# Layer-1 numerator channel sums moved partly to exact bf16 thirds, with a new TensorE unit order and contiguous statistics loads

A Trainium2 kernel in raw Bass, reviewed for correctness before it was run.

## The reference

~~~python
import numpy as np
import jax
import jax.numpy as jnp
def _softmax(x, axis=-1):
    return jax.nn.softmax(x, axis=axis)
def _gelu(x):
    return jax.nn.gelu(x, approximate=True)
def _silu(x):
    return jax.nn.silu(x)
def _sigmoid(x):
    return jax.nn.sigmoid(x)
def _layernorm(x, axis=-1, eps=1e-5):
    m = jnp.mean(x, axis=axis, keepdims=True)
    v = jnp.var(x, axis=axis, keepdims=True)
    return (x - m) / jnp.sqrt(v + eps)
def _scatter_add(tgt, idx, src, axis=0):
    return tgt.at[idx].add(src)
def _segment_sum(src, seg, n):
    return jax.ops.segment_sum(src, seg, n)
kernel_name = 'mk_conv_preact_d2_conv_nhwc384_e450c2'
def setup_inputs(seed: int = 0):
    np.random.seed(seed)
    _w = jnp.asarray
    def _rec_inputs():
        import jax
        import jax.numpy as jnp
        _gk = jax.random.key(seed)
        x = 0.0001064 + 1 * jax.random.normal(jax.random.fold_in(_gk, 1), (2, 256, 256, 384), jnp.float32)
        return x
    x = _rec_inputs()
    def _L0_conv_setup():
        import jax, jax.numpy as jnp
        import numpy as np
        WINDOW = (1, 5, 20)
        FILL = 1.0
        def box_sum(x, axis, w):
            if w == 1:
                return x
            lo = w // 2
            hi = w - lo - 1
            xm = jnp.moveaxis(x, axis, -1)
            shp = xm.shape
            xr = xm.reshape(-1, 1, shp[-1])
            k = jnp.ones((1, 1, w), x.dtype)
            y = jax.lax.conv_general_dilated(xr, k, window_strides=(1,), padding=[(lo, hi)])
            return jnp.moveaxis(y.reshape(shp), -1, axis)
        key = jax.random.key(seed)
        x = jax.random.normal(key, (2, 256, 256, 384), dtype=jnp.float32)
        return {'x': x}
    _L0_conv_all = _L0_conv_setup()
    _L0_conv_in = {k: v for k, v in _L0_conv_all.items() if k in ()}
    del _L0_conv_all
    def _L1_conv_setup():
        import jax, jax.numpy as jnp
        import numpy as np
        WINDOW = (1, 5, 20)
        FILL = 1.0
        def box_sum(x, axis, w):
            if w == 1:
                return x
            lo = w // 2
            hi = w - lo - 1
            xm = jnp.moveaxis(x, axis, -1)
            shp = xm.shape
            xr = xm.reshape(-1, 1, shp[-1])
            k = jnp.ones((1, 1, w), x.dtype)
            y = jax.lax.conv_general_dilated(xr, k, window_strides=(1,), padding=[(lo, hi)])
            return jnp.moveaxis(y.reshape(shp), -1, axis)
        key = jax.random.key(seed)
        x = jax.random.normal(key, (2, 256, 256, 384), dtype=jnp.float32)
        return {'x': x}
    _L1_conv_all = _L1_conv_setup()
    _L1_conv_in = {k: v for k, v in _L1_conv_all.items() if k in ()}
    del _L1_conv_all
    return {
        "x": x,
    }
def reference(x):
    import jax
    import jax.numpy as jnp
    def _L0_conv_ref(x):
        import jax, jax.numpy as jnp
        import numpy as np
        WINDOW = (1, 5, 20)
        FILL = 1.0
        def box_sum(x, axis, w):
            if w == 1:
                return x
            lo = w // 2
            hi = w - lo - 1
            xm = jnp.moveaxis(x, axis, -1)
            shp = xm.shape
            xr = xm.reshape(-1, 1, shp[-1])
            k = jnp.ones((1, 1, w), x.dtype)
            y = jax.lax.conv_general_dilated(xr, k, window_strides=(1,), padding=[(lo, hi)])
            return jnp.moveaxis(y.reshape(shp), -1, axis)
        w0, w1, w2 = WINDOW
        s = box_sum(box_sum(x, 1, w0), 2, w1)
        num = box_sum(s * s, 3, w2)
        d = box_sum(box_sum(box_sum(x * x, 1, w0), 2, w1), 3, w2)
        c0 = box_sum(jnp.ones((x.shape[1],), x.dtype), 0, w0)
        c1 = box_sum(jnp.ones((x.shape[2],), x.dtype), 0, w1)
        norm = c0[:, None] * c1[None, :]
        denum = d * norm[None, :, :, None]
        return jnp.nan_to_num(num / denum, nan=FILL)
    def _L1_conv_ref(x):
        import jax, jax.numpy as jnp
        import numpy as np
        WINDOW = (1, 5, 20)
        FILL = 1.0
        def box_sum(x, axis, w):
            if w == 1:
                return x
            lo = w // 2
            hi = w - lo - 1
            xm = jnp.moveaxis(x, axis, -1)
            shp = xm.shape
            xr = xm.reshape(-1, 1, shp[-1])
            k = jnp.ones((1, 1, w), x.dtype)
            y = jax.lax.conv_general_dilated(xr, k, window_strides=(1,), padding=[(lo, hi)])
            return jnp.moveaxis(y.reshape(shp), -1, axis)
        w0, w1, w2 = WINDOW
        s = box_sum(box_sum(x, 1, w0), 2, w1)
        num = box_sum(s * s, 3, w2)
        d = box_sum(box_sum(box_sum(x * x, 1, w0), 2, w1), 3, w2)
        c0 = box_sum(jnp.ones((x.shape[1],), x.dtype), 0, w0)
        c1 = box_sum(jnp.ones((x.shape[2],), x.dtype), 0, w1)
        norm = c0[:, None] * c1[None, :]
        denum = d * norm[None, :, :, None]
        return jnp.nan_to_num(num / denum, nan=FILL)
    def _gn(v, G=32, eps=1e-5):
        B_, H_, W_, C_ = v.shape
        g = v.reshape(B_, H_, W_, G, C_ // G)
        m = jnp.mean(g, axis=(1, 2, 4), keepdims=True)
        s = jnp.var(g, axis=(1, 2, 4), keepdims=True)
        return ((g - m) / jnp.sqrt(s + eps)).reshape(v.shape)
    def _ln_c(v, eps=1e-6):
        m = jnp.mean(v, axis=-1, keepdims=True)
        s = jnp.var(v, axis=-1, keepdims=True)
        return (v - m) / jnp.sqrt(s + eps)
    def _ln_t(v, eps=1e-5):
        m = jnp.mean(v, axis=-1, keepdims=True)
        s = jnp.var(v, axis=-1, keepdims=True)
        return (v - m) / jnp.sqrt(s + eps)
    def _to_tokens(v):
        B_, H_, W_, C_ = v.shape
        return v.reshape(B_, H_ * W_, C_)
    def _from_tokens(t, like):
        return t.reshape(like.shape)
    x = x + _L0_conv_ref(_gn(x))
    x = x + _L1_conv_ref(_gn(x))
    return x
_drawn_inputs = setup_inputs
def setup_inputs(seed=0):
    import zlib
    import numpy as np
    out = dict(_drawn_inputs(seed))
    spreads = {}
    factors = {}
    for name, (base, spread) in spreads.items():
        noise = np.random.default_rng([zlib.crc32(name.encode()), seed]).standard_normal(out[name].shape)
        drawn = base * np.exp(spread * noise) if base else spread * noise
        out[name] = jnp.asarray(drawn.astype(out[name].dtype))
    for name, factor in factors.items():
        out[name] = (out[name] * factor).astype(out[name].dtype)
    return out
~~~

## The kernel before

This version passed the check below.

Parts that the change does not touch are left out, as marked.

~~~python
from contextlib import ExitStack
import concourse.bass as bass
from concourse import mybir
from concourse.alu_op_type import AluOpType as ALU
F32 = mybir.dt.float32
BF16 = mybir.dt.bfloat16
ACT = mybir.ActivationFunctionType
P = 128
GROUPS = 32
EPS = 1e-5
W_BOX = 5
C_BOX = 20
C_LO = C_BOX // 2
C_HI = C_BOX - C_LO - 1
TILE_ROWS = 8
PAIRS = TILE_ROWS // 2
BODY = 2 * PAIRS
TINY = 2.0 ** -100
LN_SCALE = 2.0 ** 38
VAR_SCALE = 2.0 ** -40
LN2 = 0.6931471805599453
LN_TABLES = "natural_log_exp_and_others"
def top_half(tile):
    return tile[:].bitcast(BF16).rearrange("p k (n two) -> p k n two", two=2)[:, :, :, 1]
def similarity_layers_kernel(nc, x, out):
    B, H, W, C = x.shape
    HALVES = W // P
    KB = C // P
    CG = C // GROUPS
    SEGS = TILE_ROWS * HALVES
    PSEG = 2 * HALVES
    UNITS = 2 * KB
    TILES = H // TILE_ROWS
    NPAIR = H // 2
    LAYERS = 2
    PHASES = [(layer, b) for layer in range(LAYERS) for b in range(B)]
    NP_ = len(PHASES)
    assert W == 2 * P and C == 3 * P and TILES % 4 == 0 and B == 2 and TILES >= 8
    SPLIT = TILES // 2
    CUT = GROUPS // 2
    MID = SPLIT // 2
    UPFRONT = 2
    BESIDE = TILES - UPFRONT
    BESIDE_SPLIT = (SPLIT - UPFRONT) // 2
    BESIDE_END = BESIDE // 2
    REACH = W_BOX // 2
    WN = P + REACH
    HALF_COL = [0, P - REACH]
    c_span = [(max(0, P * k - C_HI), min(C, P * (k + 1) + C_LO)) for k in range(KB)]
    THIRDS_FROM = 1
    def tiles_of(t, b):
        return t[b].rearrange("h (j p) c -> p (h j) c", p=P)
    source = [x, out]
    target = [out, out]
    with ExitStack() as ctx:
        def sb(name, shape, dt=F32):
            return ctx.enter_context(nc.sbuf_tensor(name, shape, dt))
        def sem(name):
            return ctx.enter_context(nc.semaphore(name))
        x_both = sb("x_both", [P, 2 * SEGS, C])
        y_both = sb("y_both", [P, 2 * SEGS, C])
        x_in = [x_both[:, i * SEGS:(i + 1) * SEGS, :] for i in range(2)]
        y_out = [y_both[:, i * SEGS:(i + 1) * SEGS, :] for i in range(2)]
        stat_tiles = [x_in[0], x_in[1], y_out[0], y_out[1]]
        stat_pairs = [x_both, y_both]
        centred = [sb(f"centred{i}", [P, PSEG, C]) for i in range(2)]
        square = [sb(f"square{i}", [P, PSEG, C]) for i in range(2)]
        sT = [sb(f"sT{i}", [P, KB, 2 * W]) for i in range(2)]
        tT = [sb(f"tT{i}", [P, KB, 2 * W]) for i in range(2)]
        recip = [sb(f"recip{i}", [P, PSEG, C]) for i in range(2)]
        with nc.sbuf_tensor("beside", [P, SEGS, C], F32) as beside:
            pass
        top = [sb(f"top{i}", [P, KB, 2 * W], BF16) for i in range(2)]
        mid = [sb(f"mid{i}", [P, KB, 2 * W]) for i in range(2)]
        low = [sb(f"low{i}", [P, KB, 2 * W], BF16) for i in range(2)]
        out_stats = sb("out_stats", [P, GROUPS, SPLIT * 6])
        beside_stats = sb("beside_stats", [P, GROUPS, SPLIT * 6])
        lane_mv = [sb(f"lane_mv{b}", [P, 2, GROUPS, 2]) for b in range(B)]
        stat_tmp = sb("stat_tmp", [P, 5, GROUPS])
        stat_two = sb("stat_two", [P, 3, 2, GROUPS])
        rstd_row = sb("rstd_row", [P, C])
        mean_row = [sb(f"mean_row{i}", [P, C]) for i in range(2)]
        rstd_col = [sb(f"rstd_col{i}", [P, KB]) for i in range(NP_)]
        rvar_col = [sb(f"rvar_col{i}", [P, KB]) for i in range(NP_)]
        band_w = sb("band_w", [P, HALVES, WN])
        band_wc = sb("band_wc", [P, HALVES, WN])
        band_c = [sb(f"band_c{k}", [P, c_span[k][1] - c_span[k][0]]) for k in range(KB)]
        band_b = [sb(f"band_b{k}", [P, c_span[k][1] - c_span[k][0]], BF16) for k in range(KB)]
        band_n = [sb(f"band_n{k}", [P, c_span[k][1] - c_span[k][0]]) for k in range(KB)]
        identity = sb("identity", [P, P])
        over_p = sb("over_p", [P, P])
        bias_ln = sb("bias_ln", [P, 1])
        bias_exp = sb("bias_exp", [P, 1])
        bias_var = sb("bias_var", [P, 1])
        bias_rstd = sb("bias_rstd", [P, 1])
        width_ps = [ctx.enter_context(nc.psum_tensor(f"width_ps{i}", [P, 2 * W], F32)) for i in range(2)]
        den_ps = [ctx.enter_context(nc.psum_tensor(f"den_ps{i}", [P, 2, 512], F32)) for i in range(2)]
        num_ps = ctx.enter_context(nc.psum_tensor("num_ps", [P, 2, 512], F32))
        mean_ps = den_ps[1][:, 0, 0:GROUPS]
        var_ps = den_ps[1][:, 1, C:C + GROUPS]
        root_ps = den_ps[1][:, 1, 0:C]
        in_landed = [sem(f"in_landed{i}") for i in range(4)]
        out_added = [sem(f"out_added{i}") for i in range(2)]
        out_landed = [sem(f"out_landed{i}") for i in range(2)]
        ones_set = sem("ones_set")
        bands_cut = sem("bands_cut")
        bands_ready = sem("bands_ready")
        constants_ready = sem("constants_ready")
        pool_chain = sem("pool_chain")
        beside_landed = sem("beside_landed")
        beside_done = sem("beside_done")
        tile_measured = sem("tile_measured")
        rows_centred = sem("rows_centred")
        rows_squared = sem("rows_squared")
        width_done = sem("width_done")
        width_taken = sem("width_taken")
        mid_cut = sem("mid_cut")
        low_cut = sem("low_cut")
        den_done = sem("den_done")
        num_done = sem("num_done")
        log_done = sem("log_done")
        recip_done = sem("recip_done")
        den_used = sem("den_used")
        num_used = sem("num_used")
        near_done = sem("near_done")
        rows_out = sem("rows_out")
        stats_done = sem("stats_done")
        dve_chain = sem("dve_chain")
        means_asked = sem("means_asked")
        means_given = sem("means_given")
        log_asked = sem("log_asked")
        log_given = sem("log_given")
        mean_ready = sem("mean_ready")
        params_ready = sem("params_ready")
        def thirds_before(ph, p):
            return (ph - THIRDS_FROM) * NPAIR + p
        def pairs_before(ph):
            return ph * NPAIR
        def in_phase(ph, p):
            return (ph + 1, p - NPAIR) if isinstance(p, int) and p >= NPAIR else (ph, p)
        def is_opening(ph, p, n):
            return ph == 0 and isinstance(p, int) and p < n
        def looped(eng, n, body, peeled, cuts=()):
            calls = {at: call for at, call in cuts}
            starts = sorted({0, n} | set(calls) | {p for p in peeled} | {p + 1 for p in peeled if p + 1 < n})
            for lo, hi in zip(starts, starts[1:]):
                if calls.get(lo) is not None:
                    calls[lo]()
                if lo in peeled:
                    body(lo, lo)
                elif hi > lo:
                    with eng.Fori(lo, hi) as i:
                        body(i, lo)
        def finish_pair(ph):
            return BESIDE_END * BODY + PAIRS if ph == 0 else 2 * BODY
        chunk = GROUPS // PAIRS
        with nc.Block() as block:
            @block.sync
            def _(sp):
                view = tiles_of(x, 0)
                def measure_loads(i, lo):
                    for s in range(4):
                        if lo > 0 and s % 2 == 0:
                            sp.wait_ge(tile_measured, i * 2 + s // 2 - 1)
                        if lo == TILES // 4 - 1 and s >= 2:
                            continue
                        sp.dma_start(stat_tiles[s][:], view[:, bass.ds((i * 4 + s) * SEGS, SEGS), :]
                                     ).then_inc(in_landed[s], 16)
                looped(sp, TILES // 4, measure_loads, [0, TILES // 4 - 1])
                for part in range(2):
                    cs = slice(part * CUT * CG, (part + 1) * CUT * CG)
                    sp.dma_start(y_both[:, :, cs], view[:, (TILES - 2) * SEGS:TILES * SEGS, cs]
                                 ).then_inc(in_landed[2 + part], 16)
                for s in range(2):
                    sp.wait_ge(tile_measured, TILES // 2 - 1)
                    sp.dma_start(x_in[s][:], tiles_of(x, 0)[:, s * SEGS:(s + 1) * SEGS, :]
                                 ).then_inc(in_landed[s], 16)
                def load_beside(n):
                    sp.dma_start(beside[:], tiles_of(x, 1)[:, bass.ds((UPFRONT + n) * SEGS, SEGS), :]
                                 ).then_inc(beside_landed, 16)
                for s in range(UPFRONT):
                    sp.wait_ge(means_asked, 1)
                    sp.dma_start(y_out[s][:], tiles_of(x, 1)[:, s * SEGS:(s + 1) * SEGS, :]
                                 ).then_inc(in_landed[2 + s], 16)
                    if s == 0:
                        load_beside(0)
                sp.wait_ge(beside_done, 3)
                load_beside(1)
                for ph, (layer, b) in enumerate(PHASES):
# ... lines 190 to 192 left out
                    def move_tiles(i, lo):
                        last = lo == bodies - 1
                        for s in range(2):
                            m = i * 2 + s
                            if layer == 0:
                                sp.wait_ge(rows_out, pairs_before(ph) + (m + 1) * PAIRS)
                            elif not (last and ph + 1 == NP_):
                                sp.wait_ge(rows_centred, pairs_before(ph) + (m + 1) * PAIRS)
                            if not last:
                                sp.dma_start(x_in[s][:], src[:, bass.ds((m + 2) * SEGS, SEGS), :]
                                             ).then_inc(in_landed[s], 16)
                            elif ph + 1 < NP_:
                                nl, nb = PHASES[ph + 1]
                                if nl > 0:
                                    for o in range(2):
                                        sp.wait_ge(out_landed[o], 16 * (TILES // 2) * (nb + 1))
                                sp.dma_start(x_in[s][:], tiles_of(source[nl], nb)[:, s * SEGS:(s + 1) * SEGS, :]
                                             ).then_inc(in_landed[s], 16)
# ... lines 211 to 213 left out
                            if ph == 0 and lo < BESIDE_END - 1:
                                sp.wait_ge(beside_done, (m + 2) * 3)
                                load_beside(m + 2)
                    looped(sp, bodies, move_tiles, [bodies - 1], [(BESIDE_END - 1, None)] if ph == 0 else [])
                for s in range(2):
                    sp.wait_ge(out_landed[s], 16 * (TILES // 2) * B)
                    sp.wait_ge(out_added[s], 16 * PAIRS * (TILES // 2) * B)
            def loads_before(ph):
                return TILES // 4 + ph * (TILES // 2)
            @block.gpsimd
            def _(pool):
                pool.wait_ge(ones_set, 1)
                cuts = 0
                for j in range(HALVES):
                    for band in (band_w, band_wc):
# ... lines 229 to 232 left out
                        cuts += 1
                        pool.wait_ge(pool_chain, cuts)
                        nc.gpsimd.affine_select(out=band[:, j, :], in_=band[:, j, :], compare_op=ALU.is_ge, fill=0.0,
                                                base=REACH - off, pattern=[[-1, WN]], channel_multiplier=1
                                                ).then_inc(bands_cut, 1)
                for k in range(KB):
                    lo, hi = c_span[k]
                    n = hi - lo
                    nc.gpsimd.affine_select(out=band_c[k][:], in_=band_c[k][:], compare_op=ALU.is_ge, fill=0.0,
                                            base=lo - P * k + C_HI, pattern=[[1, n]], channel_multiplier=-1
                                            ).then_inc(pool_chain, 1)
                    cuts += 1
                    pool.wait_ge(pool_chain, cuts)
                    nc.gpsimd.affine_select(out=band_c[k][:], in_=band_c[k][:], compare_op=ALU.is_ge, fill=0.0,
                                            base=P * k + C_LO - lo, pattern=[[-1, n]], channel_multiplier=1
                                            ).then_inc(bands_cut, 1)
                nc.gpsimd.affine_select(out=identity[:], in_=identity[:], compare_op=ALU.is_equal, fill=0.0, base=0,
                                        pattern=[[1, P]], channel_multiplier=-1).then_inc(bands_cut, 1)
                def centre(ph, p, i, e):
                    slot, g = e // PAIRS, e % PAIRS
                    if isinstance(p, int) and p == 0:
                        pool.wait_ge(mean_ready, ph + 1)
                    if g == 0:
                        pool.wait_ge(in_landed[slot], (loads_before(ph) + i + 1) * 16)
                    if not (ph == 0 and isinstance(p, int) and p < 2):
                        pool.wait_ge(width_done, (ph * NPAIR + p - 1) * UNITS)
                    nc.gpsimd.tensor_tensor(centred[e % 2][:], x_in[slot][:, g * PSEG:(g + 1) * PSEG, :],
                                            mean_row[ph % 2][:].unsqueeze(1).to_broadcast([P, PSEG, C]),
                                            ALU.subtract).then_inc(rows_centred, 1)
                def add_ratio(ph, p, i, e):
                    slot, g = e // PAIRS, e % PAIRS
                    pool.wait_ge(num_used, (ph * NPAIR + p + 1) * 2)
                    if PHASES[ph][0] > 0:
                        nc.gpsimd.dma_start(tiles_of(out, PHASES[ph][1])[:, bass.ds(p * PSEG, PSEG), :],
                                            y_out[slot][:, g * PSEG:(g + 1) * PSEG, :], accum_op=ALU.add
                                            ).then_inc(out_added[slot], 16)
                        return
                    nc.gpsimd.tensor_tensor(y_out[slot][:, g * PSEG:(g + 1) * PSEG, :],
                                            x_in[slot][:, g * PSEG:(g + 1) * PSEG, :],
                                            y_out[slot][:, g * PSEG:(g + 1) * PSEG, :],
                                            ALU.subtract).then_inc(rows_out, 1)
                def cut_low(ph, p, par):
                    pool.wait_ge(mid_cut, (thirds_before(ph, p) + 1) * KB)
                    nc.gpsimd.tensor_tensor(low[par][:], mid[par][:], top_half(mid[par]), ALU.subtract
                                            ).then_inc(low_cut, 1)
                centre(0, 0, 0, 0)
                pool.wait_ge(params_ready, 1)
                centre(0, 1, 0, 1)
                for ph in range(NP_):
                    def tiles(i, lo):
                        first, last = lo == 0, lo == NPAIR // BODY - 1
                        for e in range(BODY):
                            p = i * BODY + e
                            ph1, p1 = in_phase(ph, NPAIR if last and e == BODY - 1 else p + 1)
                            cuts = THIRDS_FROM <= ph1 < NP_
                            if last and e + 2 >= BODY:
                                if ph + 1 < NP_:
                                    centre(ph + 1, e + 2 - BODY, 0, e + 2 - BODY)
                            else:
                                centre(ph, p + 2, i + (e + 2) // BODY, (e + 2) % BODY)
                            if e > 0:
                                add_ratio(ph, p - 1, i, e - 1)
                            elif not first:
                                add_ratio(ph, p - 1, i - 1, BODY - 1)
                            elif ph > 0:
                                add_ratio(ph - 1, NPAIR - 1, TILES // 2 - 1, BODY - 1)
                            if cuts:
                                cut_low(ph1, p1, (e + 1) % 2)
                    looped(pool, NPAIR // BODY, tiles, [0, NPAIR // BODY - 1])
                add_ratio(NP_ - 1, NPAIR - 1, TILES // 2 - 1, BODY - 1)
            @block.scalar
            def _(act):
                act.preload_act_table_set(LN_TABLES)
                act.wait_ge(constants_ready, 1)
                def finish_logs(ph):
                    n = ph + 1
# ... lines 309 to 314 left out
                def squares(ph, p, par, half):
                    if half == 0:
                        act.wait_ge(rows_centred, ph * NPAIR + p + 1)
                        if not is_opening(ph, p, 2):
                            act.wait_ge(width_done, (ph * NPAIR + p - 2) * UNITS + KB)
                    h = slice(2 * half, 2 * half + 2)
                    nc.scalar.activation(square[par][:, h, :], centred[par][:, h, :], ACT.Square
                                         ).then_inc(rows_squared, 1)
                def take(ph, p, par, k, is_t):
                    u = k if is_t else KB + k
                    if is_t and k == 0 and isinstance(p, int) and p == 0:
                        act.wait_ge(params_ready, ph + 1)
                    if k == 0 and not is_opening(ph, p, 2):
                        act.wait_ge(den_done if is_t else num_done, (ph * NPAIR + p - 1) * 2)
                    act.wait_ge(width_done, (ph * NPAIR + p) * UNITS + u + 1)
                    src = width_ps[u % 2][:]
                    if is_t:
                        kept = top[par] if ph >= THIRDS_FROM else tT[par]
                        nc.scalar.activation(kept[:, k, :], src, ACT.Copy, scale=rvar_col[ph][:, k:k + 1]
                                             ).then_inc(width_taken, 1)
                    else:
                        nc.scalar.activation(sT[par][:, k, :], src, ACT.Square, scale=rstd_col[ph][:, k:k + 1]
                                             ).then_inc(width_taken, 1)
                def logs(ph, p, par, h):
                    if not is_opening(ph, p, 2):
# ... lines 340 to 381 left out
            def _(pe):
                pe.wait_ge(bands_ready, 1)
                pe.wait_ge(constants_ready, 1)
                def finish_part(ph, part):
                    pe.wait_ge(means_asked, 3 * ph + part)
                    if part < 3:
                        for half in range(2):
                            last = nc.tensor.matmul((mean_ps, var_ps)[part - 1], over_p[:],
                                                    stat_two[:, 2 * (part - 1), half, :],
                                                    start=(half == 0), stop=(half == 1))
                    else:
                        for k in range(KB):
                            last = nc.tensor.transpose(root_ps[:, P * k:P * (k + 1)],
                                                       rstd_row[:, P * k:P * (k + 1)], identity[:])
                    last.then_inc(means_given, 1)
                def width_unit(ph, p, par, k, is_t):
                    u, pair = (k if is_t else KB + k), ph * NPAIR + p
                    if k == 0 and is_t:
                        pe.wait_ge(rows_squared, (pair + 1) * 2)
                    if k == 0 and not is_t:
                        pe.wait_ge(rows_centred, pair + 1)
                    if not (is_opening(ph, p, 1) and u < 2):
                        pe.wait_ge(width_taken, pair * UNITS + u - 1)
                    if ph >= THIRDS_FROM and 2 <= u < 5:
                        pe.wait_ge(mid_cut, thirds_before(ph, p) * KB + u - 1)
                    data = square[par] if is_t else centred[par]
                    band = band_wc if is_t else band_w
                    bank = width_ps[u % 2]
                    for r in range(2):
                        for j in range(HALVES):
                            at = r * W + HALF_COL[j]
                            last = nc.tensor.matmul(bank[:, at:at + WN], data[:, r * 2 + j, P * k:P * (k + 1)],
                                                    band[:, j, :], start=(r == 0 and j == 0),
                                                    stop=(r == 1 and j == 1), skip_group_check=True)
                    last.then_inc(width_done, 1)
                def channel_unit(ph, p, par, i, is_num):
                    pair, h = ph * NPAIR + p, i // 2
                    if i == 0:
                        pe.wait_ge(width_taken, pair * UNITS + (UNITS if is_num else KB))
                        if not is_num and ph >= THIRDS_FROM:
                            pe.wait_ge(mid_cut, (thirds_before(ph, p) + 1) * KB)
                    if is_num:
                        bank, data = num_ps[:, i % 2, :], sT[par]
                        if i % 2 == 0 and not (is_opening(ph, p, 1) and h == 0):
                            pe.wait_ge(num_used, pair * 2 + h)
                    else:
                        bank, data = den_ps[h][:, i % 2, :], tT[par]
                        if i % 2 == 0 and not is_opening(ph, p, 1):
                            pe.wait_ge(den_used, pair * 2 + h - 1)
                    at = (i // 2) * W + (i % 2) * P
                    if is_num or ph < THIRDS_FROM:
                        for k in range(KB):
                            lo, hi = c_span[k]
                            band = band_n if is_num and PHASES[ph][0] > 0 else band_c
                            last = nc.tensor.matmul(bank[:, lo:hi], data[:, k, at:at + P], band[k][:],
                                                    start=(k == 0), stop=(k == KB - 1), skip_group_check=True)
                    else:
                        thirds = (top[par], top_half(mid[par]), low[par])
                        for n, k in [(n, k) for k in range(KB) for n in range(2)] + [(2, k) for k in range(KB)]:
                            if i == 0 and n == 2 and k == 0:
                                pe.wait_ge(low_cut, thirds_before(ph, p) + 1)
                            lo, hi = c_span[k]
                            last = nc.tensor.matmul(bank[:, lo:hi], thirds[n][:, k, at:at + P], band_b[k][:],
                                                    start=(n == 0 and k == 0), stop=(n == 2 and k == KB - 1),
                                                    skip_group_check=True)
                    if i % 2 == 1:
                        last.then_inc(num_done if is_num else den_done, 1)
                def step(ph, p, par):
                    ph1, p1 = in_phase(ph, p + 1)
                    finishing = ph + 1 < NP_ and isinstance(p, int) and p == finish_pair(ph)
                    for what in ("F1", "D0", "D1", "T0", "F2", "N0", "T1", "F3", "N1", "T2", "D2", "D3", "S0", "S1",
                                 "N2", "S2", "N3"):
                        n = int(what[1])
                        if what[0] == "F":
                            if finishing:
                                finish_part(ph + 1, n)
                        elif what[0] in "DN":
                            if what == "D2" and finishing:
                                pe.wait_ge(params_ready, ph + 2)
                            channel_unit(ph, p, par, n, what[0] == "N")
                        elif ph1 < NP_:
                            width_unit(ph1, p1, 1 - par, n, int(what[0] == "T"))
                for part in (1, 2):
                    finish_part(0, part)
                width_unit(0, 0, 0, 0, 1)
                finish_part(0, 3)
                for u in range(1, UNITS):
                    width_unit(0, 0, 0, u % KB, int(u < KB))
                pe.wait_ge(params_ready, 1)
                for ph in range(NP_):
                    def pairs(i, lo):
                        step(ph, i * 2, 0)
                        step(ph, i * 2 + 1, 1)
                    looped(pe, NPAIR // 2, pairs,
                           [0, NPAIR // 2 - 1] + ([finish_pair(ph) // 2] if ph + 1 < NP_ else []))
            @block.vector
            def _(dve):
                links = [0]
                def link(instruction):
                    links[0] += 1
                    instruction.then_inc(dve_chain, 1)
                    dve.wait_ge(dve_chain, links[0])
                for j in range(HALVES):
                    nc.vector.memset(band_w[:, j, :], 1.0)
                    nc.vector.memset(band_wc[:, j, :], float(W_BOX))
                for k in range(KB):
                    nc.vector.memset(band_c[k][:], 1.0)
                nc.vector.memset(identity[:], 1.0).then_inc(ones_set, 1)
                nc.vector.memset(over_p[:], 0.5 / P)
# ... lines 491 to 494 left out
                def measure(tile, groups, stats, column):
                    for g in groups:
                        last = nc.vector.bn_stats(stats[:, g, bass.ds(column * 6, 6)],
                                                  tile[:, :, CG * g:CG * (g + 1)])
                    return last
                def lane_totals(b, half, groups, stats):
                    for g in groups:
                        last = nc.vector.bn_aggr(lane_mv[b][:, half, g, :], stats[:, g, :])
                    link(last)
                def opening_totals(half, groups):
                    for g in groups:
                        last = nc.vector.bn_aggr(lane_mv[0][:, half, g, :], out_stats[:, g, 0:SPLIT // 2 * 6])
                    link(last)
                def measure_two(base, i, s):
                    for o in range(2):
# ... lines 510 to 518 left out
                measure_two(SPLIT // 4, SPLIT // 4 - 1, 0)
                for part in range(2):
                    groups = range(part * CUT, (part + 1) * CUT)
                    dve.wait_ge(in_landed[2 + part], TILES // 4 * 16)
                    link(measure(y_both, groups, out_stats, SPLIT // 2 - 1))
                    if part == 0:
                        dve.wait_ge(tile_measured, TILES // 2 - 1)
                    opening_totals(1, groups)
                dve.wait_ge(bands_cut, 2 * HALVES + KB + 1)
                for d in range(REACH):
                    for j, col in ((0, d), (1, WN - 1 - d)):
                        last = nc.vector.tensor_scalar(band_wc[:, j, col:col + 1], band_w[:, j, col:col + 1],
                                                       float(REACH + 1 + d), None, ALU.mult)
                for k in range(KB):
                    nc.vector.tensor_scalar(band_n[k][:], band_c[k][:], -1.0, None, ALU.mult)
                    last = nc.vector.tensor_copy(band_b[k][:], band_c[k][:])
                last.then_inc(bands_ready, 1)
                def ask_means(ph):
                    if ph > 0:
                        dve.wait_ge(den_used, (pairs_before(ph - 1) + finish_pair(ph - 1)) * 2)
                    nc.vector.tensor_copy(stat_two[:, 0, :, :], lane_mv[PHASES[ph][1]][:, :, :, 0]
                                          ).then_inc(means_asked, 1)
                def finish(ph):
                    b = PHASES[ph][1]
                    asked, logs = 3 * ph, ph + 1
                    mean_l, var_l = lane_mv[b][:, :, :, 0], lane_mv[b][:, :, :, 1]
                    dve.wait_ge(means_given, asked + 1)
                    mean = mean_ps
                    link(nc.vector.tensor_tensor(stat_two[:, 1, :, :], mean_l,
                                                 mean.unsqueeze(1).to_broadcast([P, 2, GROUPS]), ALU.subtract))
                    link(nc.vector.tensor_tensor(stat_two[:, 1, :, :], stat_two[:, 1, :, :], stat_two[:, 1, :, :],
                                                 ALU.mult))
                    nc.vector.tensor_tensor(stat_two[:, 2, :, :], stat_two[:, 1, :, :], var_l, ALU.add
                                            ).then_inc(means_asked, 1)
                    nc.vector.tensor_copy(mean_row[ph % 2][:].rearrange("p (g c) -> p g c", c=CG),
                                          mean.unsqueeze(2).to_broadcast([P, GROUPS, CG])
                                          ).then_inc(mean_ready, 1)
                    dve.wait_ge(means_given, asked + 2)
                    nc.vector.tensor_copy(stat_tmp[:, 2, :], var_ps).then_inc(log_asked, 1)
                    dve.wait_ge(log_asked, logs)
                    link(nc.vector.tensor_scalar(stat_tmp[:, 0, :], stat_tmp[:, 2, :], EPS, None, ALU.add))
                    dve.wait_ge(log_given, 2 * logs)
                    link(nc.vector.tensor_tensor(stat_tmp[:, 1, :], stat_tmp[:, 4, :], stat_tmp[:, 4, :], ALU.mult))
                    link(nc.vector.tensor_tensor(stat_tmp[:, 1, :], stat_tmp[:, 1, :], stat_tmp[:, 0, :], ALU.mult))
                    link(nc.vector.tensor_scalar(stat_tmp[:, 1, :], stat_tmp[:, 1, :], -0.5, 1.5, ALU.mult, ALU.add))
                    link(nc.vector.tensor_tensor(stat_tmp[:, 1, :], stat_tmp[:, 1, :], stat_tmp[:, 4, :], ALU.mult))
                    nc.vector.tensor_copy(rstd_row[:].rearrange("p (g c) -> p g c", c=CG),
                                          stat_tmp[:, 1, :].unsqueeze(2).to_broadcast([P, GROUPS, CG])
                                          ).then_inc(means_asked, 1)
                    dve.wait_ge(means_given, asked + 3)
                    link(nc.vector.tensor_copy(rstd_col[ph][:], root_ps.rearrange(
                        "p (k n) -> p k n", n=P)[:, :, 0]))
                    nc.vector.tensor_tensor(rvar_col[ph][:], rstd_col[ph][:], rstd_col[ph][:], ALU.mult
                                            ).then_inc(params_ready, 1)
                    dve.wait_ge(params_ready, ph + 1)
                def cut_mid(ph, p, par, k):
                    dve.wait_ge(width_taken, (ph * NPAIR + p) * UNITS + k + 1)
                    nc.vector.scalar_tensor_tensor(mid[par][:, k, :], width_ps[k % 2][:], rvar_col[ph][:, k:k + 1],
                                                   top[par][:, k, :], ALU.mult, ALU.subtract).then_inc(mid_cut, 1)
                def approach(ph, p, par, h):
                    dve.wait_ge(recip_done, (ph * NPAIR + p) * 2 + h + 1)
                    near = den_ps[h][:, :, 0:C]
                    nc.vector.scalar_tensor_tensor(near, near, TINY, recip[par][:, 2 * h:2 * h + 2, :],
                                                   ALU.add, ALU.mult).then_inc(near_done, 1)
                def correct(ph, p, par, h):
                    dve.wait_ge(near_done, (ph * NPAIR + p) * 2 + h + 1)
# ... lines 585 to 606 left out
                def measure_output(ph, i, lo, e, part):
# ... lines 608 to 638 left out
                    if part == 0:
                        return
                    last.then_inc(stats_done, 1)
                    if ends and early:
                        dve.wait_ge(stats_done, tile * PAIRS + q + 1)
                        lane_totals(*ends, quarter[:chunk // 2], out_stats)
                def measure_beside(ph, i, lo, e, part):
# ... lines 646 to 666 left out
                    if part == 2:
                        last.then_inc(beside_done, 1)
                ask_means(0)
                finish(0)
# ... lines 671 to 707 left out
def kernel(x):
# ... lines 709 to 713 left out
    xin = nc.dram_tensor("in_x_dram", a.shape, mybir.dt.from_np(a.dtype), kind="ExternalInput").ap()
    out = nc.dram_tensor("out_0_dram", a.shape, mybir.dt.from_np(a.dtype), kind="ExternalOutput").ap()
# ... lines 716 to 719 left out
~~~

## The change

In the second layer, the numerator channel-box matmuls of the odd width half replace fp32 operands with three bf16 pieces for the first two channel blocks. GpSimd cuts the pieces exactly from `sT` into the space of `tT`, which is idle after phase 0, and the third block stays fp32. TensorE runs the next pair's width units T1 and T2 earlier in those phases, so that it has work while GpSimd cuts. The opening statistics loads of `x[0]` read one contiguous run per partition, since the statistics do not depend on which lane holds a pixel.

~~~diff
--- before.py
+++ after.py
@@ -19,8 +19,10 @@
 LN_SCALE = 2.0 ** 38
 VAR_SCALE = 2.0 ** -40
 LN2 = 0.6931471805599453
 LN_TABLES = "natural_log_exp_and_others"
+def upper(blocks):
+    return blocks.bitcast(BF16).rearrange("p a (n two) -> p a n two", two=2)[:, :, :, 1]
 def top_half(tile):
     return tile[:].bitcast(BF16).rearrange("p k (n two) -> p k n two", two=2)[:, :, :, 1]
 def similarity_layers_kernel(nc, x, out):
     B, H, W, C = x.shape
@@ -47,8 +49,10 @@
     WN = P + REACH
     HALF_COL = [0, P - REACH]
     c_span = [(max(0, P * k - C_HI), min(C, P * (k + 1) + C_LO)) for k in range(KB)]
     THIRDS_FROM = 1
+    NUM_FROM = B
+    NUM_KS = 2
     def tiles_of(t, b):
         return t[b].rearrange("h (j p) c -> p (h j) c", p=P)
     source = [x, out]
     target = [out, out]
@@ -72,8 +76,12 @@
             pass
         top = [sb(f"top{i}", [P, KB, 2 * W], BF16) for i in range(2)]
         mid = [sb(f"mid{i}", [P, KB, 2 * W]) for i in range(2)]
         low = [sb(f"low{i}", [P, KB, 2 * W], BF16) for i in range(2)]
+        num_mid = [tT[i][:, 0, :].rearrange("p (a n) -> p a n", n=P) for i in range(2)]
+        num_low = [tT[i][:, 1, :].bitcast(BF16)[:, 0:2 * W].rearrange("p (a n) -> p a n", n=P) for i in range(2)]
+        num_src = [sT[i][:].rearrange("p k (r j n) -> p (k r) j n", j=HALVES, n=P)[:, 0:2 * NUM_KS, 1, :]
+                   for i in range(2)]
         out_stats = sb("out_stats", [P, GROUPS, SPLIT * 6])
         beside_stats = sb("beside_stats", [P, GROUPS, SPLIT * 6])
         lane_mv = [sb(f"lane_mv{b}", [P, 2, GROUPS, 2]) for b in range(B)]
         stat_tmp = sb("stat_tmp", [P, 5, GROUPS])
@@ -86,8 +94,9 @@
         band_wc = sb("band_wc", [P, HALVES, WN])
         band_c = [sb(f"band_c{k}", [P, c_span[k][1] - c_span[k][0]]) for k in range(KB)]
         band_b = [sb(f"band_b{k}", [P, c_span[k][1] - c_span[k][0]], BF16) for k in range(KB)]
         band_n = [sb(f"band_n{k}", [P, c_span[k][1] - c_span[k][0]]) for k in range(KB)]
+        band_m = [sb(f"band_m{k}", [P, c_span[k][1] - c_span[k][0]], BF16) for k in range(NUM_KS)]
         identity = sb("identity", [P, P])
         over_p = sb("over_p", [P, P])
         bias_ln = sb("bias_ln", [P, 1])
         bias_exp = sb("bias_exp", [P, 1])
@@ -115,8 +124,10 @@
         width_done = sem("width_done")
         width_taken = sem("width_taken")
         mid_cut = sem("mid_cut")
         low_cut = sem("low_cut")
+        num_mid_cut = sem("num_mid_cut")
+        num_low_cut = sem("num_low_cut")
         den_done = sem("den_done")
         num_done = sem("num_done")
         log_done = sem("log_done")
         recip_done = sem("recip_done")
@@ -133,8 +144,10 @@
         mean_ready = sem("mean_ready")
         params_ready = sem("params_ready")
         def thirds_before(ph, p):
             return (ph - THIRDS_FROM) * NPAIR + p
+        def num_thirds_before(ph, p):
+            return (ph - NUM_FROM) * NPAIR + p
         def pairs_before(ph):
             return ph * NPAIR
         def in_phase(ph, p):
             return (ph + 1, p - NPAIR) if isinstance(p, int) and p >= NPAIR else (ph, p)
@@ -157,15 +170,16 @@
         with nc.Block() as block:
             @block.sync
             def _(sp):
                 view = tiles_of(x, 0)
+                runs = x[0].rearrange("h w c -> (h w) c").rearrange("(t p s) c -> p t s c", p=P, s=SEGS)
                 def measure_loads(i, lo):
                     for s in range(4):
                         if lo > 0 and s % 2 == 0:
                             sp.wait_ge(tile_measured, i * 2 + s // 2 - 1)
                         if lo == TILES // 4 - 1 and s >= 2:
                             continue
-                        sp.dma_start(stat_tiles[s][:], view[:, bass.ds((i * 4 + s) * SEGS, SEGS), :]
+                        sp.dma_start(stat_tiles[s][:].unsqueeze(1), runs[:, bass.ds(i * 4 + s, 1), :, :]
                                      ).then_inc(in_landed[s], 16)
                 looped(sp, TILES // 4, measure_loads, [0, TILES // 4 - 1])
                 for part in range(2):
                     cs = slice(part * CUT * CG, (part + 1) * CUT * CG)
@@ -274,8 +288,15 @@
                 def cut_low(ph, p, par):
                     pool.wait_ge(mid_cut, (thirds_before(ph, p) + 1) * KB)
                     nc.gpsimd.tensor_tensor(low[par][:], mid[par][:], top_half(mid[par]), ALU.subtract
                                             ).then_inc(low_cut, 1)
+                def cut_num(ph, p, par):
+                    pool.wait_ge(width_taken, (ph * NPAIR + p) * UNITS + KB + NUM_KS)
+                    nc.gpsimd.tensor_tensor(num_mid[par], num_src[par], upper(num_src[par]), ALU.subtract
+                                            ).then_inc(num_mid_cut, 1)
+                    pool.wait_ge(num_mid_cut, num_thirds_before(ph, p) + 1)
+                    nc.gpsimd.tensor_tensor(num_low[par], num_mid[par], upper(num_mid[par]), ALU.subtract
+                                            ).then_inc(num_low_cut, 1)
                 centre(0, 0, 0, 0)
                 pool.wait_ge(params_ready, 1)
                 centre(0, 1, 0, 1)
                 for ph in range(NP_):
@@ -289,8 +310,10 @@
                                 if ph + 1 < NP_:
                                     centre(ph + 1, e + 2 - BODY, 0, e + 2 - BODY)
                             else:
                                 centre(ph, p + 2, i + (e + 2) // BODY, (e + 2) % BODY)
+                            if ph >= NUM_FROM:
+                                cut_num(ph, p, e % 2)
                             if e > 0:
                                 add_ratio(ph, p - 1, i, e - 1)
                             elif not first:
                                 add_ratio(ph, p - 1, i - 1, BODY - 1)
@@ -428,9 +451,23 @@
                         bank, data = den_ps[h][:, i % 2, :], tT[par]
                         if i % 2 == 0 and not is_opening(ph, p, 1):
                             pe.wait_ge(den_used, pair * 2 + h - 1)
                     at = (i // 2) * W + (i % 2) * P
-                    if is_num or ph < THIRDS_FROM:
+                    if is_num and ph >= NUM_FROM and i % 2 == 1:
+                        lo, hi = c_span[KB - 1]
+                        nc.tensor.matmul(bank[:, lo:hi], data[:, KB - 1, at:at + P], band_n[KB - 1][:],
+                                         start=True, stop=False, skip_group_check=True)
+                        thirds = (upper(num_src[par]), upper(num_mid[par]), num_low[par])
+                        for n, k in [(n, k) for n in range(3) for k in range(NUM_KS)]:
+                            if i == 1 and n == 1 and k == 0:
+                                pe.wait_ge(num_mid_cut, num_thirds_before(ph, p) + 1)
+                            if i == 1 and n == 2 and k == 0:
+                                pe.wait_ge(num_low_cut, num_thirds_before(ph, p) + 1)
+                            lo, hi = c_span[k]
+                            last = nc.tensor.matmul(bank[:, lo:hi], thirds[n][:, 2 * k + h, :], band_m[k][:],
+                                                    start=False, stop=(n == 2 and k == NUM_KS - 1),
+                                                    skip_group_check=True)
+                    elif is_num or ph < THIRDS_FROM:
                         for k in range(KB):
                             lo, hi = c_span[k]
                             band = band_n if is_num and PHASES[ph][0] > 0 else band_c
                             last = nc.tensor.matmul(bank[:, lo:hi], data[:, k, at:at + P], band[k][:],
@@ -448,10 +485,13 @@
                         last.then_inc(num_done if is_num else den_done, 1)
                 def step(ph, p, par):
                     ph1, p1 = in_phase(ph, p + 1)
                     finishing = ph + 1 < NP_ and isinstance(p, int) and p == finish_pair(ph)
-                    for what in ("F1", "D0", "D1", "T0", "F2", "N0", "T1", "F3", "N1", "T2", "D2", "D3", "S0", "S1",
-                                 "N2", "S2", "N3"):
+                    order = (("F1", "D0", "D1", "T0", "T1", "F2", "N0", "T2", "F3", "N1", "D2", "D3", "S0", "S1",
+                              "N2", "S2", "N3") if ph >= NUM_FROM else
+                             ("F1", "D0", "D1", "T0", "F2", "N0", "T1", "F3", "N1", "T2", "D2", "D3", "S0", "S1",
+                              "N2", "S2", "N3"))
+                    for what in order:
                         n = int(what[1])
                         if what[0] == "F":
                             if finishing:
                                 finish_part(ph + 1, n)
@@ -530,8 +570,10 @@
                         last = nc.vector.tensor_scalar(band_wc[:, j, col:col + 1], band_w[:, j, col:col + 1],
                                                        float(REACH + 1 + d), None, ALU.mult)
                 for k in range(KB):
                     nc.vector.tensor_scalar(band_n[k][:], band_c[k][:], -1.0, None, ALU.mult)
+                    if k < NUM_KS:
+                        nc.vector.tensor_scalar(band_m[k][:], band_c[k][:], -1.0, None, ALU.mult)
                     last = nc.vector.tensor_copy(band_b[k][:], band_c[k][:])
                 last.then_inc(bands_ready, 1)
                 def ask_means(ph):
                     if ph > 0:
~~~

## The check

The check is the build for the chip, then a run in the instruction-level simulator with its race detector on. The run must end, and the outputs must be finite and agree with the reference within bounds. The ways it can end:

A. it passes
B. a data race: two accesses to the same memory (SBUF, PSUM or DRAM) that nothing orders, a PSUM bank conflict among them
C. a semaphore race: a wait that different increments can meet, or an increment or clear that is not ordered with a wait and can change what the wait sees
D. deadlock or hang: instructions wait on each other for ever, whether the build finds the cycle, the simulator stops, or the run times out
E. NaN or inf turns up in an output or on the way
F. wrong values: finite, but they differ from the reference by more than the check allows
G. a read of memory that was never written or still holds another tile's data, or an access out of bounds
H. the build refuses the kernel: no space, an operand or instruction that the hardware rules do not allow, or a check of the builder such as low-precision accumulation
I. the chip stops the program with an error

## The review, before the run

**Statistics loads.** Tile t of `view` covers pixels 2048t to 2048t+2047. `runs` covers the same set as t·2048 + p·16 + s. The last two tiles, still loaded through `view`, therefore complement tiles 0 to 29. Counts per lane are unchanged, and `x_in` is reloaded in the old layout before phase 0. Both sides are [P,1,16,384]. Safe.

**Split arithmetic.** `num_src` is [P,4,128] with index a = 2k+r and j fixed at 1, which matches `thirds[n][:, 2 * k + h, :]` for odd i. Truncation leaves at most 16 bits in `num_mid` and 8 in `num_low`, so bf16 holds the pieces exactly. `band_m` is 0 or -1, the sign of `band_n`. Safe.

**PSUM group.** The fp32 matmul for k=2 starts the bank on columns 247:384. The Trainium skill's PSUM page says a starting matmul clears the written-bits of the whole bank in the quadrants it writes. Columns 0:138 and 119:266 then overwrite or add correctly with `start=False`. `last` is set before `num_done`.

**Buffers.** `cut_num` waits for `width_taken` at pair·6+5, so S0 and S1 are written. TensorE waits for `num_mid_cut` and `num_low_cut` in N1. Reuse two pairs later is ordered: N3 raises `num_done`, ScalarE's `take` of S0 waits for it, and its `width_taken` gates the next `cut_num`. The same chain protects `sT` against overwriting during the cut. In the visible code `tT` has no other use after phase 0. Both new semaphores rise once per pair from one engine, so thresholds (ph-2)·128+p+1 match.

**GpSimd order.** `cut_num(p)` needs S1(p), which TensorE issues in step p-1. `centre(p+2)` already waits for S2(p). No new cycle appears here.

**Space.** The visible tensors come to about 223.4 KB per partition, and `band_m` adds 570 bytes before padding. This fits only with a reduced descriptor scratch, which the earlier version already needed. A small risk remains.

**TensorE order: least trusted.** T1 waits for the same `width_taken` value as N0, so moving it is harmless by itself. T2 is different. `if ph >= THIRDS_FROM and 2 <= u < 5` makes T2 wait for `cut_mid` k=0 of the next pair. The old order had F3 before T2; the new one has `"T2", "F3", "N1"`.

The F parts run in phase 2 at `finish_pair(2)` = 16, to prepare phase 3. There T2 is for pair 17 and waits for `mid_cut` ≥ (128+17)·3+1 = 436. F3 gives `means_given` = 12, and VectorE's `finish(3)` waits for it with `dve.wait_ge(means_given, asked + 3)`.

If VectorE runs `finish(3)` before `cut_mid(2, 17, …, 0)`, TensorE waits in T2 for VectorE while VectorE waits for F3, queued behind T2. Neither can move.

The VectorE main loop is not shown, so that order must be inferred. F1 precedes T0, so `ask_means(3)` must precede that `cut_mid`. `finish` is one straight block. Pair 16 is exactly a body boundary (2·BODY), and `looped` accepts a callable at such a cut. The only visible user of `cuts` passes `None`, so ScalarE or VectorE probably passes the callable.

A boundary call to `finish` on VectorE puts it ahead of the pair-17 cut. A boundary call to `finish_logs` on ScalarE leads to the same order: ScalarE would wait for `log_asked` before taking T0(17), so `cut_mid` could not have come before `finish` in the passing version.

The old sequence tolerated this because F1, F2 and F3 all preceded T2. The new one is safe only if `cut_mid` k=0 runs ahead of `finish`. No shown line establishes that.

In ordinary steps T2 before N1 also requires that VectorE does not consume N1(p) before cutting k=0 of p+1. The natural order satisfies that.

Chances: A 0.31, B 0.03, C 0.01, D 0.57, E 0.01, F 0.02, G 0.01, H 0.04, I 0.00.

Forecast: D

## The result

The version deadlocked.

~~~text
DeadlockException: Deadlock detected!
simulate(): machine quiescent with 45 timeline(s) still parked — deadlock:
  core 0 I-14668: parked on SemWait { wait: SyncWait { sync_type: semaphore, id: 135, ant_name: Some("means_given"), wait_mode: sem_ge_imm, wait_value: Some(12), wait_reg: None }, receive_overhead_ns: 7 }
  core 0 I-14670: parked on DeviceAcquire { device: Engine { engine: DVE, component: WAIT_STAGE }, role: OTHER, parts: DeviceParts { mask: 65535, mode: 0 } }
  core 0 I-14673: parked on DeviceAcquire { device: Engine { engine: DVE, component: WAIT_STAGE }, role: OTHER, parts: DeviceParts { mask: 65535, mode: 0 } }
  core 0 I-15799: parked on SemWait { wait: SyncWait { sync_type: semaphore, id: 116, ant_name: Some("rows_centred"), wait_mode: sem_ge_reg, wait_value: None, wait_reg: Some("SP_tmp_292") }, receive_overhead_ns: 0 }
  core 0 I-15839: parked on DeviceAcquire { device: Engine { engine: Pool, component: WAIT_STAGE }, role: OTHER, parts: DeviceParts { mask: 65535, mode: 0 } }
  core 0 I-2684: parked on SemWait { wait: SyncWait { sync_type: semaphore, id: 118, ant_name: Some("width_done"), wait_mode: sem_ge_imm, wait_value: Some(1641), wait_reg: None }, receive_overhead_ns: 8 }
  core 0 I-2685: parked on DeviceAcquire { device: Engine { engine: Activation, component: WAIT_STAGE }, role: OTHER, parts: DeviceParts { mask: 65535, mode: 0 } }
  core 0 I-2687: parked on DeviceAcquire { device: Engine { engine: Activation, component: WAIT_STAGE }, role: OTHER, parts: DeviceParts { mask: 65535, mode: 0 } }
  core 0 I-5388: parked on DeviceAcquire { device: Engine { engine: PE, component: WAIT_STAGE }, role: OTHER, parts: DeviceParts { mask: 65535, mode: 0 } }
  core 0 I-5388: parked on SemWait { wait: SyncWait { sync_type: semaphore, id: 120, ant_name: Some("mid_cut"), wait_mode: sem_ge_imm, wait_value: Some(436), wait_reg: None }, receive_overhead_ns: 29 }
  core 0 I-5389: parked on DeviceAcquire { device: Engine { engine: PE, component: WAIT_STAGE }, role: OTHER, parts: DeviceParts { mask: 65535, mode: 0 } }
  core 0 I-5390: parked on DeviceAcquire { device: Engine { engine: PE, component: WAIT_STAGE }, role: OTHER, parts: DeviceParts { mask: 65535, mode: 0 } }
  core 0 I-5391: parked on DeviceAcquire { device: Engine { engine: PE, component: WAIT_STAGE }, role: OTHER, parts: DeviceParts { mask: 65535, mode: 0 } }
  core 0 I-5393: parked on DeviceAcquire { device: Engine { engine: PE, component: WAIT_STAGE }, role: OTHER, parts: DeviceParts { mask: 65535, mode: 0 } }
[cut]
~~~

## The repair

A later version passed the same check. Against the failing version:

~~~diff
--- before.py
+++ after.py
@@ -481,19 +481,19 @@
                             last = nc.tensor.matmul(bank[:, lo:hi], thirds[n][:, k, at:at + P], band_b[k][:],
                                                     start=(n == 0 and k == 0), stop=(n == 2 and k == KB - 1),
                                                     skip_group_check=True)
                     if i % 2 == 1:
                         last.then_inc(num_done if is_num else den_done, 1)
                 def step(ph, p, par):
                     ph1, p1 = in_phase(ph, p + 1)
                     finishing = ph + 1 < NP_ and isinstance(p, int) and p == finish_pair(ph)
                     order = (("F1", "D0", "D1", "T0", "T1", "F2", "N0", "T2", "F3", "N1", "D2", "D3", "S0", "S1",
-                              "N2", "S2", "N3") if ph >= NUM_FROM else
+                              "N2", "S2", "N3") if ph >= NUM_FROM and not finishing else
                              ("F1", "D0", "D1", "T0", "F2", "N0", "T1", "F3", "N1", "T2", "D2", "D3", "S0", "S1",
                               "N2", "S2", "N3"))
                     for what in order:
                         n = int(what[1])
                         if what[0] == "F":
                             if finishing:
                                 finish_part(ph + 1, n)
                         elif what[0] in "DN":
                             if what == "D2" and finishing:
~~~

## Why

The fault lies in one place: the new order string for `ph >= NUM_FROM`. It reads `"T1", "F2", "N0", "T2", "F3", "N1"`, where the earlier string has `"F3", "N1", "T2"`. T2 now stands ahead of F3.

The F parts act only when `finishing` is true. That needs `ph + 1 < NP_` and `p == finish_pair(ph)`. With `BODY` = 8, `finish_pair(2)` is 16. Phases 0 and 1 use the old string, and phase 3 never finishes. So exactly one step meets the new string with live F parts: phase 2, pair 16, which prepares phase 3.

**TensorE in code order:** F1, D0, D1, T0, T1, F2, N0, T2, F3. T2 there is `width_unit` for pair 17 with u = 2. Its wait is `thirds_before(ph, p) * KB + u - 1`, that is ((2-1)·128 + 17)·3 + 1 = 436. The tool prints `mid_cut` with value 436 on I-5388. D0 of the same step had already passed a wait for (144+1)·3 = 435, so `mid_cut` stood at 435. The missing increment is `cut_mid` for pair 17, k = 0.

**VectorE in code order:** I-14668 waits for `means_given` ≥ 12. This is `dve.wait_ge(means_given, asked + 3)` in `finish(3)`, with `asked` = 9. `cut_mid` for pair 17, k = 0 comes behind it. Its own need is `width_taken` ≥ 273·6 + 1 = 1639. ScalarE is parked on `width_done` ≥ 1641 = 1638 + 2 + 1, the take of T2, so it had already passed the takes of T0 and T1. Nothing but VectorE's own queue held the cut back.

So TensorE at T2 waits for a cut queued behind `finish(3)`. VectorE in `finish(3)` waits for F3, which TensorE has queued behind T2. ScalarE waits for T2 itself. SyncE's wait on `rows_centred` and the Pool entry need no further cause, though the print does not trace them.

The old string was free of this. T1 has u = 1, outside `2 <= u < 5`, so no width unit before F3 waited on `mid_cut`.

**The repair** adds `and not finishing` to the condition. In that one step the old string applies, F3 comes before T2, `finish(3)` completes, and the cut follows. This is a cure, because the cycle no longer exists. Every other step of phases 2 and 3 keeps the new string, where the F entries do nothing. The passing run shows no failure from T2 ahead of N1 in those steps.

The diff has one hunk. It leaves `runs`, `cut_num`, `band_m`, `num_mid`, `num_low` and the mixed fp32 and bf16 accumulation as they were, and the repaired version passes with them. They had nothing to do with the fault. Moving `"F3"` ahead of `"T2"` in the new string should also break the cycle (not run).

**Not settled:** the VectorE main loop is left out, so the position of `finish(3)` before the cut comes from the parked waits and the counts, not from a printed line.

## On a chip

A chip would hang as well. The two waits stand in the engines' own programs, the Trainium skill's "TensorE: Matmul & The Clock Gate" has VectorE as strict FIFO and TensorE's matmuls in program order, and "Debugging Trainium Hangs" names unsatisfiable semaphore waits as a cause of hangs. No chip run is shown.

## The review in hindsight

The review was right in letter and mechanism. The step that decided it was setting the one finishing step of phase 2 beside the new string: "T2 is for pair 17 and waits for `mid_cut` ≥ (128+17)·3+1 = 436. F3 gives `means_given` = 12". Both numbers appear in the tool text.

The order on VectorE had to be inferred, since its main loop is left out. The review said so: "No shown line establishes that." It argued from F1 preceding T0 that `ask_means(3)` must come before the cut, and from pair 16 being a body boundary that `finish` follows as a block. The parked waits bear out the result. They do not show whether a boundary callable is how `finish(3)` gets there.

Its other reservations were closed by the repaired version's pass: T2 ahead of N1 in ordinary steps, and space in SBUF. That pass also agrees with its finding that the split arithmetic is safe.

## What to carry to other kernels

When an engine's work order is changed, check it again in the rare step that carries extra entries, here the phase handover, and not only in the steady step. For each entry moved earlier, list the waits inside it, find which engine gives each increment, and see what that engine waits for ahead of it. If that is something the moving engine now issues later, the two block each other. T1 here has no such wait on `mid_cut`, and its move was not what blocked. Buffer reuse and the other waits of a moved entry still need their own check.
